# A change to a kernel

A Trainium2 kernel in raw Bass. Each change is traced through the code before it is run; then its result is given, and at the end why.

## The inputs

From the reference program:

~~~python
kernel_name = 'mk_cond_resid_d2_seqx_r4_ab7e6a'
_drawn_inputs = setup_inputs
def setup_inputs(seed: int=0):
    np.random.seed(seed)
    _w = jnp.asarray
    def _rec_inputs():
        import jax
        import jax.numpy as jnp
        _rk = jax.random.key(seed)
        x = -0.000125 + 0.9999 * jax.random.normal(jax.random.fold_in(_rk, 1), (8, 256, 256), jnp.float32)
        _lenS = 256 - jax.random.randint(jax.random.fold_in(_rk, 7), (8,), 0, max(1, 256 // 4) + 1, jnp.int32)
        _lenS2 = 256 - jax.random.randint(jax.random.fold_in(_rk, 8), (8,), 0, max(1, 256 // 4) + 1, jnp.int32)
        cond_1024 = -0.00493535 + 1.00056 * jax.random.normal(jax.random.fold_in(_rk, 11), (8, 256), jnp.float32)
        return (x, cond_1024)
    x, cond_1024 = _rec_inputs()
    def _L0_cond_setup():
        import jax, jax.numpy as jnp
        import numpy as np
        N, T, D, H = (64, 128, 256, 256)
        key = jax.random.key(seed)
        k1, k2, k3, k4 = jax.random.split(key, 4)
        x = jax.random.normal(k1, (N, T, D), dtype=jnp.float32)
        h0 = jax.random.normal(k2, (N, H), dtype=jnp.float32)
        Wx = jax.random.normal(k3, (D, H), dtype=jnp.float32) / np.sqrt(D)
        Wh = jax.random.normal(k4, (H, H), dtype=jnp.float32) / np.sqrt(H)
        b = jnp.zeros((H,), dtype=jnp.float32)
        return {'x': x, 'h0': h0, 'Wx': Wx, 'Wh': Wh, 'b': b}
    _L0_cond_all = _L0_cond_setup()
    _L0_cond_in = {k: v for k, v in _L0_cond_all.items() if k in ('Wx', 'Wh', 'b')}
    del _L0_cond_all
    def _L1_cond_setup():
        import jax, jax.numpy as jnp
        import numpy as np
        import math
        D = 256
        H = 256
        key = jax.random.key(seed)
        k1, k2, k3, k4 = jax.random.split(key, 4)
        x = jax.random.normal(k1, (64, 128, D), dtype=jnp.float32)
        h0 = jax.random.normal(k2, (64, H), dtype=jnp.float32)
        Wx = jax.random.normal(k3, (D, 4 * H), dtype=jnp.float32) / math.sqrt(D)
        Wh = jax.random.normal(k4, (H, 4 * H), dtype=jnp.float32) / math.sqrt(H)
        b = jnp.zeros((4 * H,), dtype=jnp.float32)
        return {'x': x, 'h0': h0, 'Wx': Wx, 'Wh': Wh, 'b': b}
    _L1_cond_all = _L1_cond_setup()
    _L1_cond_in = {k: v for k, v in _L1_cond_all.items() if k in ('Wx', 'Wh', 'b')}
    del _L1_cond_all
    return {'x': x, 'cond_1024': cond_1024, 'L0_cond_Wx': _L0_cond_in['Wx'], 'L0_cond_Wh': _L0_cond_in['Wh'], 'L0_cond_b': _L0_cond_in['b'], 'L1_cond_Wx': _L1_cond_in['Wx'], 'L1_cond_Wh': _L1_cond_in['Wh'], 'L1_cond_b': _L1_cond_in['b']}
def setup_inputs(seed=0):
    import zlib
    import numpy as np
    out = dict(_drawn_inputs(seed))
    spreads = {'L0_cond_b': (0.0, 0.1), 'L1_cond_b': (0.0, 0.285)}
    factors = {}
    for name, (base, spread) in spreads.items():
        noise = np.random.default_rng([zlib.crc32(name.encode()), seed]).standard_normal(out[name].shape)
        drawn = base * np.exp(spread * noise) if base else spread * noise
        out[name] = jnp.asarray(drawn.astype(out[name].dtype))
    for name, factor in factors.items():
        out[name] = (out[name] * factor).astype(out[name].dtype)
    return out
~~~

## The kernel

This version passes the check below.

~~~python
import concourse.bass as bass
from concourse import mybir
from contextlib import ExitStack
BATCH, T, D = 8, 256, 256
GATES = 4
TILES, LANES = 4, 32
HALVES = D // (TILES * LANES)
F = HALVES * LANES
PHASES = LANES // BATCH
GROUPS = T // PHASES
BLOCKS = GATES * HALVES
RING = 2
STEPS = RING * PHASES
LEAD = 2
LOOP_GROUPS = GROUPS - 2 * RING
def two_layer_program(nc, x, cond, rnn_wx_d, rnn_wh_d, rnn_b_d, lstm_wx_d, lstm_wh_d, lstm_b_d, out):
    fp32 = mybir.dt.float32
    ALU = mybir.AluOpType
    TANH = mybir.ActivationFunctionType.Tanh
    COPY = mybir.ActivationFunctionType.Copy
    ctx = ExitStack()
    with ctx:
        def sbuf(name, shape):
            return ctx.enter_context(nc.sbuf_tensor(name, shape, fp32))
        def sem(name):
            return ctx.enter_context(nc.semaphore(name))
        rnn_wx = sbuf("rnn_wx", [128, HALVES, TILES, F])
        rnn_wh = sbuf("rnn_wh", [128, HALVES, TILES, F])
        lstm_wx = sbuf("lstm_wx", [128, HALVES, TILES, GATES * F])
        lstm_wh = sbuf("lstm_wh", [128, HALVES, TILES, GATES * F])
        rnn_b = sbuf("rnn_b", [128, TILES, F])
        lstm_b = sbuf("lstm_b", [128, TILES, GATES * F])
        ones = sbuf("ones", [128, LANES])
        x_down = sbuf("x_down", [128, GROUPS, HALVES, LANES])
        cond_down = sbuf("cond_down", [128, HALVES, BATCH])
        x_in = sbuf("x_in", [128, RING, HALVES, LANES])
        x1_in = sbuf("x1_in", [128, RING, HALVES, LANES])
        rnn_h = sbuf("rnn_h", [128, STEPS, HALVES, LANES])
        lstm_h = sbuf("lstm_h", [128, PHASES, HALVES, LANES])
        rnn_z = sbuf("rnn_z", [128, HALVES, LANES])
        lstm_z = sbuf("lstm_z", [128, BLOCKS, LANES])
        gates = sbuf("gates", [128, BLOCKS + HALVES, BATCH])
        terms = sbuf("terms", [128, 2 * HALVES, BATCH])
        tanh_c = sbuf("tanh_c", [128, HALVES, BATCH])
        y_down = sbuf("y_down", [128, RING, HALVES, LANES])
        rnn_acc = [ctx.enter_context(nc.psum_tensor(f"rnn_acc{r}", [128, 512], fp32)) for r in range(RING)]
        lstm_acc = [ctx.enter_context(nc.psum_tensor(f"lstm_acc{r}", [128, 512], fp32)) for r in range(RING)]
        x_loaded = sem("x_loaded")
        x_rest_loaded = sem("x_rest_loaded")
        cond_loaded = sem("cond_loaded")
        rnn_wx_loaded = sem("rnn_wx_loaded")
        rnn_wh_loaded = sem("rnn_wh_loaded")
        lstm_wx_loaded = sem("lstm_wx_loaded")
        lstm_wh_loaded = sem("lstm_wh_loaded")
        rnn_b_loaded = sem("rnn_b_loaded")
        lstm_b_loaded = sem("lstm_b_loaded")
        stored = [sem(f"stored{r}") for r in range(RING)]
        bias_zeroed = sem("bias_zeroed")
        ones_ready = sem("ones_ready")
        rnn_h_zeroed = sem("rnn_h_zeroed")
        lstm_h_zeroed = sem("lstm_h_zeroed")
        lstm_b_scaled = sem("lstm_b_scaled")
        lstm_wx_scaled = sem("lstm_wx_scaled")
        lstm_wh_scaled = sem("lstm_wh_scaled")
        rnn_z_ready = sem("rnn_z_ready")
        rnn_z_turned = sem("rnn_z_turned")
        rnn_h_ready = sem("rnn_h_ready")
        x1_ready = sem("x1_ready")
        lstm_z_ready = sem("lstm_z_ready")
        lstm_z_turned = sem("lstm_z_turned")
        gates_ready = sem("gates_ready")
        terms_ready = sem("terms_ready")
        c_ready = sem("c_ready")
        tanh_c_ready = sem("tanh_c_ready")
        lstm_h_ready = sem("lstm_h_ready")
        y_ready = sem("y_ready")
        x_in_ready = sem("x_in_ready")
        FIRST_X = RING + 1
        def cols(p):
            return slice(BATCH * (p % PHASES), BATCH * (p % PHASES + 1))
        block = ctx.enter_context(nc.Block())
        @block.sync
        def _(sp):
            sp.dma_start(x_down[:, 0:FIRST_X], x[:, 0:FIRST_X]).then_inc(x_loaded, 16)
            sp.dma_start(rnn_wx[:], rnn_wx_d).then_inc(rnn_wx_loaded, 16)
            sp.dma_start(rnn_wh[:], rnn_wh_d).then_inc(rnn_wh_loaded, 16)
            sp.wait_ge(bias_zeroed, 2)
            sp.dma_start(rnn_b[0:1], rnn_b_d).then_inc(rnn_b_loaded, 16)
            sp.dma_start(lstm_b[0:1], lstm_b_d).then_inc(lstm_b_loaded, 16)
            sp.dma_start(x_down[:, FIRST_X:GROUPS], x[:, FIRST_X:GROUPS]).then_inc(x_rest_loaded, 16)
            def store(g, r):
                sp.wait_ge(y_ready, g * PHASES + PHASES)
                sp.dma_start(out[:, bass.ds(g, 1)], y_down[:, r:r + 1]).then_inc(stored[r], 16)
            with sp.Fori(0, GROUPS // RING) as n:
                for r in range(RING):
                    store(n * RING + r, r)
            for r in range(RING):
                sp.wait_ge(stored[r], 16 * GROUPS // RING)
        @block.gpsimd
        def _(pool):
            nc.gpsimd.memset(rnn_b[:], 0.0).then_inc(bias_zeroed, 1)
            nc.gpsimd.memset(lstm_b[:], 0.0).then_inc(bias_zeroed, 1)
            def add_x1(g, r, p, slot):
                nc.gpsimd.tensor_tensor(x1_in[:, r, :, cols(p)],
                                        x_down[:, bass.ds(g, 1), :, cols(p)].rearrange("q o k c -> q (o k) c"),
                                        rnn_h[:, slot, :, cols(p + 1)], ALU.add).then_inc(x1_ready, 1)
            def copy_x(g, r):
                nc.gpsimd.tensor_copy(x_in[:, r], x_down[:, bass.ds(g, 1)].rearrange("q o k c -> q (o k) c")) \
                    .then_inc(x_in_ready, 1)
            def period(g, r, rnn=True, next_x=True):
                for p in range(PHASES):
                    if rnn:
                        pool.wait_ge(rnn_h_ready, (g + LEAD) * PHASES + p + 2)
                        pool.wait_ge(y_ready, g * PHASES + p + 1)
                        add_x1(g + LEAD, r, p, (PHASES * r + p + 1) % STEPS)
                    if next_x and p == 0:
                        copy_x(g + LEAD + 1, (r + LEAD + 1) % RING)
            pool.wait_ge(x_loaded, 16)
            for g in range(LEAD):
                for p in range(PHASES):
                    pool.wait_ge(rnn_h_ready, g * PHASES + p + 2)
                    add_x1(g, g, p, (PHASES * g + p + 1) % STEPS)
            pool.wait_ge(x_rest_loaded, 16)
            with pool.Fori(0, LOOP_GROUPS // RING) as n:
                for r in range(RING):
                    period(n * RING + r, r)
            for g in range(LOOP_GROUPS, GROUPS - LEAD):
                period(g, g % RING, next_x=g + LEAD + 1 < GROUPS)
        @block.scalar
        def _(act):
            act.dma_start(cond_down[:], cond).then_inc(cond_loaded, 16)
            act.dma_start(lstm_wx[:], lstm_wx_d).then_inc(lstm_wx_loaded, 16)
            act.dma_start(lstm_wh[:], lstm_wh_d).then_inc(lstm_wh_loaded, 16)
            act.wait_ge(cond_loaded, 16)
            act.wait_ge(rnn_h_zeroed, 1)
            nc.scalar.activation(rnn_h[:, 0, :, cols(0)], cond_down[:], COPY).then_inc(rnn_h_ready, 1)
            def rnn_tanh(s, r, p):
                slot = (PHASES * r + p + 1) % STEPS
                act.wait_ge(rnn_z_turned, s + 1)
                nc.scalar.activation(rnn_h[:, slot, :, cols(p + 1)], rnn_z[:, :, cols(p)], TANH) \
                    .then_inc(rnn_h_ready, 1)
            def period(g, r, rnn=True):
                for p in range(PHASES):
                    t = g * PHASES + p
                    act.wait_ge(lstm_z_turned, t + 1)
                    nc.scalar.activation(gates[:, 0:BLOCKS], lstm_z[:, :, cols(p)], TANH).then_inc(gates_ready, 1)
                    act.wait_ge(c_ready, t + 2)
                    nc.scalar.activation(tanh_c[:], gates[:, BLOCKS:], TANH, scale=0.5).then_inc(tanh_c_ready, 1)
                    if rnn:
                        rnn_tanh((g + LEAD) * PHASES + p, r, p)
            for s in range(STEPS):
                rnn_tanh(s, s // PHASES, s % PHASES)
            with act.Fori(0, LOOP_GROUPS // RING) as n:
                for r in range(RING):
                    period(n * RING + r, r)
            for g in range(LOOP_GROUPS, GROUPS):
                period(g, g % RING, rnn=g + LEAD < GROUPS)
        @block.vector
        def _(dve):
            nc.vector.memset(rnn_h[:], 0.0).then_inc(rnn_h_zeroed, 1)
            nc.vector.memset(ones[:], 0.0).then_inc(ones_ready, 1)
            dve.wait_ge(ones_ready, 1)
            nc.vector.memset(ones[0:1], 1.0).then_inc(ones_ready, 1)
            nc.vector.memset(lstm_h[:], 0.0).then_inc(lstm_h_zeroed, 1)
            nc.vector.memset(gates[:, BLOCKS:], 0.0).then_inc(c_ready, 1)
            dve.wait_ge(cond_loaded, 16)
            dve.wait_ge(lstm_h_zeroed, 1)
            nc.vector.tensor_scalar(lstm_h[:, 0, :, cols(0)], cond_down[:], 2.0, None, ALU.mult).then_inc(lstm_h_ready, 1)
            def rnn_turn(s, r):
                dve.wait_ge(rnn_z_ready, s + 1)
                nc.vector.transpose(rnn_z[:].rearrange("q k c -> q (k c)"), rnn_acc[r][:, 0:F]).then_inc(rnn_z_turned, 1)
            def scale(w, sigmoid, tanh, signal):
                view = w.rearrange("q (j n) -> q j n", j=TILES)
                nc.vector.tensor_scalar(view[:, :, 0:3 * F], view[:, :, 0:3 * F], sigmoid, None, ALU.mult) \
                    .then_inc(signal, 1)
                if tanh != 1.0:
                    nc.vector.tensor_scalar(view[:, :, 3 * F:], view[:, :, 3 * F:], tanh, None, ALU.mult) \
                        .then_inc(signal, 1)
            def period(n, g, r, rnn=True):
                for p in range(PHASES):
                    t = g * PHASES + p
                    dve.wait_ge(lstm_z_ready, t + 1)
                    nc.vector.transpose(lstm_z[:].rearrange("q k c -> q (k c)"), lstm_acc[r][:, 0:GATES * F]) \
                        .then_inc(lstm_z_turned, 1)
                    dve.wait_ge(gates_ready, t + 1)
                    nc.vector.scalar_tensor_tensor(out=terms[:], in0=gates[:, 0:2 * HALVES], scalar=1.0,
                                                   in1=gates[:, 3 * HALVES:5 * HALVES],
                                                   op0=ALU.add, op1=ALU.mult).then_inc(terms_ready, 1)
                    dve.wait_ge(terms_ready, t + 1)
                    nc.vector.scalar_tensor_tensor(out=gates[:, BLOCKS:], in0=terms[:, HALVES:], scalar=0.5,
                                                   in1=terms[:, 0:HALVES],
                                                   op0=ALU.mult, op1=ALU.add).then_inc(c_ready, 1)
                    dve.wait_ge(tanh_c_ready, t + 1)
                    h = lstm_h[:, (p + 1) % PHASES, :, cols(p + 1)]
                    nc.vector.scalar_tensor_tensor(out=h, in0=gates[:, 2 * HALVES:3 * HALVES], scalar=1.0,
                                                   in1=tanh_c[:], op0=ALU.add, op1=ALU.mult).then_inc(lstm_h_ready, 1)
                    if p == 0:
                        dve.wait_ge(stored[r], n * 16)
                    dve.wait_ge(lstm_h_ready, t + 2)
                    dve.wait_ge(x1_ready, t + 1)
                    nc.vector.scalar_tensor_tensor(out=y_down[:, r, :, cols(p)], in0=h, scalar=0.5,
                                                   in1=x1_in[:, r, :, cols(p)],
                                                   op0=ALU.mult, op1=ALU.add).then_inc(y_ready, 1)
                    if rnn:
                        rnn_turn((g + LEAD) * PHASES + p, r)
            for s in range(STEPS):
                rnn_turn(s, s // PHASES)
                if s == 0:
                    dve.wait_ge(lstm_wx_loaded, 16)
                    for k in range(HALVES):
                        scale(lstm_wx[:, k].rearrange("q j n -> q (j n)"), 0.5, 1.0, lstm_wx_scaled)
                if s == 1:
                    dve.wait_ge(lstm_b_loaded, 16)
                    scale(lstm_b[:].rearrange("q j n -> q (j n)"), 0.5, 1.0, lstm_b_scaled)
                if s == 2:
                    dve.wait_ge(lstm_wh_loaded, 16)
                    for k in range(HALVES):
                        scale(lstm_wh[:, k].rearrange("q j n -> q (j n)"), 0.25, 0.5, lstm_wh_scaled)
            with dve.Fori(0, LOOP_GROUPS // RING) as n:
                for r in range(RING):
                    period(n, n * RING + r, r)
            for g in range(LOOP_GROUPS, GROUPS):
                period(g // RING, g, g % RING, rnn=g + LEAD < GROUPS)
        @block.tensor
        def _(pe):
            def add_product(acc, stationary, moving, start=False):
                m, n = stationary.shape[-1], moving.shape[-1]
                for j in range(TILES):
                    last = nc.tensor.matmul(acc[LANES * j:LANES * j + m, 0:n], stationary, moving[:, j],
                                            start=start, stop=True, skip_group_check=True,
                                            tile_position=(0, LANES * j))
                return last
            def rnn_input(g, r, stationary):
                add_product(rnn_acc[r], ones[:], rnn_b[:], start=True)
                for k in range(HALVES):
                    add_product(rnn_acc[r], stationary[:, k], rnn_wx[:, k])
            def rnn_step(s, r, p):
                slot, m = PHASES * r + p, BATCH * (p + 1)
                pe.wait_ge(rnn_h_ready, s + 1)
                for k in range(HALVES):
                    last = add_product(rnn_acc[r], rnn_h[:, slot, k, 0:m], rnn_wh[:, k])
                last.then_inc(rnn_z_ready, 1)
            def lstm_input(piece, r):
                if piece == 0:
                    add_product(lstm_acc[r], ones[:], lstm_b[:], start=True)
                else:
                    add_product(lstm_acc[r], x1_in[:, r, piece - 1], lstm_wx[:, piece - 1])
            def lstm_step(t, r, p):
                m = BATCH * (p + 1)
                pe.wait_ge(lstm_h_ready, t + 1)
                for k in range(HALVES):
                    last = add_product(lstm_acc[r], lstm_h[:, p, k, 0:m], lstm_wh[:, k])
                last.then_inc(lstm_z_ready, 1)
            def period(g, r, rnn=True, next_rnn=True, next_lstm=True):
                nxt = (r + 1) % RING
                for p in range(PHASES):
                    lstm_step(g * PHASES + p, r, p)
                    if rnn:
                        rnn_step((g + LEAD) * PHASES + p, r, p)
                    if next_lstm and p <= HALVES:
                        if p == 1:
                            pe.wait_ge(x1_ready, (g + 2) * PHASES)
                        lstm_input(p, nxt)
                    if next_rnn and p == PHASES - 1:
                        pe.wait_ge(x_in_ready, g + 1)
                        rnn_input(g + LEAD + 1, nxt, x_in[:, nxt])
            pe.wait_ge(ones_ready, 2)
            pe.wait_ge(rnn_b_loaded, 16)
            pe.wait_ge(x_loaded, 16)
            pe.wait_ge(rnn_wx_loaded, 16)
            rnn_input(0, 0, x_down[:, 0])
            pe.wait_ge(rnn_wh_loaded, 16)
            for s in range(STEPS):
                rnn_step(s, s // PHASES, s % PHASES)
                if s == 0:
                    rnn_input(1, 1, x_down[:, 1])
                if s == PHASES:
                    rnn_input(2, 0, x_down[:, 2])
                    pe.wait_ge(lstm_b_scaled, 1)
                    lstm_input(0, 0)
                    pe.wait_ge(lstm_wx_scaled, HALVES)
                if s == PHASES + 1:
                    pe.wait_ge(x1_ready, PHASES)
                    lstm_input(1, 0)
                    lstm_input(2, 0)
            pe.wait_ge(lstm_wh_scaled, 2 * HALVES)
            with pe.Fori(0, LOOP_GROUPS // RING) as n:
                for r in range(RING):
                    period(n * RING + r, r)
            for g in range(LOOP_GROUPS, GROUPS):
                period(g, g % RING, rnn=g + LEAD < GROUPS, next_rnn=g + LEAD + 1 < GROUPS,
                       next_lstm=g + 1 < GROUPS)
def kernel(x, cond_1024, L0_cond_Wx, L0_cond_Wh, L0_cond_b, L1_cond_Wx, L1_cond_Wh, L1_cond_b):
    import numpy as np
    import concourse.bacc as bacc
    from concourse.bass_utils import run_bass_kernel_spmd
    def down(a, lead):
        return a.reshape(TILES, HALVES, LANES, *a.shape[1:]).swapaxes(1, 2).reshape(TILES * LANES, HALVES, *a.shape[1:])
    def by_tile(w):
        lead = w.shape[:-1]
        return np.moveaxis(w.reshape(*lead, -1, TILES, F), -2, -3).reshape(*lead, TILES, -1)
    def weights(w):
        return by_tile(down(np.asarray(w), 0))
    xt = np.asarray(x).reshape(BATCH, GROUPS, PHASES, D).transpose(3, 1, 2, 0).reshape(D, GROUPS, LANES)
    arrays = {
        "x": down(xt, 0).transpose(0, 2, 1, 3),
        "cond": down(np.asarray(cond_1024).T, 0),
        "rnn_wx": weights(L0_cond_Wx), "rnn_wh": weights(L0_cond_Wh),
        "rnn_b": by_tile(np.asarray(L0_cond_b)[None]),
        "lstm_wx": weights(L1_cond_Wx), "lstm_wh": weights(L1_cond_Wh),
        "lstm_b": by_tile(np.asarray(L1_cond_b)[None]),
    }
    arrays = {f"{name}_dram": np.ascontiguousarray(a) for name, a in arrays.items()}
    nc = bacc.Bacc("TRN2", target_bir_lowering=False, num_devices=1)
    args = [nc.dram_tensor(name, a.shape, mybir.dt.from_np(a.dtype), kind="ExternalInput").ap()
            for name, a in arrays.items()]
    out = nc.dram_tensor("y_dram", (TILES * LANES, GROUPS, HALVES, LANES), mybir.dt.float32, kind="ExternalOutput").ap()
    two_layer_program(nc, *args, out)
    got = run_bass_kernel_spmd(nc, [arrays], core_ids=[0]).results[0]["y_dram"]
    got = got.reshape(TILES, LANES, GROUPS, HALVES, PHASES, BATCH).transpose(5, 2, 4, 0, 3, 1)
    return np.ascontiguousarray(got.reshape(BATCH, T, D))
~~~

## The check

Each version is built for the chip and then run in the instruction-level simulator with its race detector on. The run must end, and the outputs must be finite and agree with the reference within bounds. A version can fail by a data race, a semaphore race, a deadlock, NaN or inf, wrong values, a read of memory that it has not written, or a refusal by the build. The simulator fills memory that was never written with NaN and refuses most reads of bytes that still belong to an earlier tile.

## Change 1, to the kernel above

~~~diff
--- before.py
+++ after.py
@@ -75,7 +75,7 @@
         lstm_h_ready = sem("lstm_h_ready")
         y_ready = sem("y_ready")
         x_in_ready = sem("x_in_ready")
-        FIRST_X = RING + 1
+        FIRST_X = LEAD + 1
         def cols(p):
             return slice(BATCH * (p % PHASES), BATCH * (p % PHASES + 1))
         block = ctx.enter_context(nc.Block())
@@ -100,10 +100,10 @@
         def _(pool):
             nc.gpsimd.memset(rnn_b[:], 0.0).then_inc(bias_zeroed, 1)
             nc.gpsimd.memset(lstm_b[:], 0.0).then_inc(bias_zeroed, 1)
-            def add_x1(g, r, p, slot):
-                nc.gpsimd.tensor_tensor(x1_in[:, r, :, cols(p)],
-                                        x_down[:, bass.ds(g, 1), :, cols(p)].rearrange("q o k c -> q (o k) c"),
-                                        rnn_h[:, slot, :, cols(p + 1)], ALU.add).then_inc(x1_ready, 1)
+            def add_x1(x_group, r, p):
+                nc.gpsimd.tensor_tensor(x1_in[:, r, :, cols(p)], x_group[:, :, cols(p)],
+                                        rnn_h[:, (PHASES * r + p + 1) % STEPS, :, cols(p + 1)],
+                                        ALU.add).then_inc(x1_ready, 1)
             def copy_x(g, r):
                 nc.gpsimd.tensor_copy(x_in[:, r], x_down[:, bass.ds(g, 1)].rearrange("q o k c -> q (o k) c")) \
                     .then_inc(x_in_ready, 1)
@@ -112,14 +112,15 @@
                     if rnn:
                         pool.wait_ge(rnn_h_ready, (g + LEAD) * PHASES + p + 2)
                         pool.wait_ge(y_ready, g * PHASES + p + 1)
-                        add_x1(g + LEAD, r, p, (PHASES * r + p + 1) % STEPS)
+                        add_x1(x_in[:, r], r, p)
                     if next_x and p == 0:
                         copy_x(g + LEAD + 1, (r + LEAD + 1) % RING)
             pool.wait_ge(x_loaded, 16)
             for g in range(LEAD):
                 for p in range(PHASES):
                     pool.wait_ge(rnn_h_ready, g * PHASES + p + 2)
-                    add_x1(g, g, p, (PHASES * g + p + 1) % STEPS)
+                    add_x1(x_down[:, g], g, p)
+            copy_x(LEAD, 0)
             pool.wait_ge(x_rest_loaded, 16)
             with pool.Fori(0, LOOP_GROUPS // RING) as n:
                 for r in range(RING):
@@ -262,7 +263,7 @@
                             pe.wait_ge(x1_ready, (g + 2) * PHASES)
                         lstm_input(p, nxt)
                     if next_rnn and p == PHASES - 1:
-                        pe.wait_ge(x_in_ready, g + 1)
+                        pe.wait_ge(x_in_ready, g + 2)
                         rnn_input(g + LEAD + 1, nxt, x_in[:, nxt])
             pe.wait_ge(ones_ready, 2)
             pe.wait_ge(rnn_b_loaded, 16)
@@ -275,7 +276,7 @@
                 if s == 0:
                     rnn_input(1, 1, x_down[:, 1])
                 if s == PHASES:
-                    rnn_input(2, 0, x_down[:, 2])
+                    rnn_input(LEAD, 0, x_down[:, LEAD])
                     pe.wait_ge(lstm_b_scaled, 1)
                     lstm_input(0, 0)
                     pe.wait_ge(lstm_wx_scaled, HALVES)
~~~

### Trace

1. The diff in order.
- `FIRST_X = LEAD + 1`: the split of the `x_down` load.
- `add_x1(x_group, r, p)`: its x operand becomes a parameter, and the `rnn_h` slot is computed inside.
- Loop `add_x1(x_in[:, r], r, p)`: Pool now reads the `x_in` ring instead of `x_down`.
- Prologue `add_x1(x_down[:, g], g, p)`, then the new `copy_x(LEAD, 0)`, which writes `x_in[:, 0]` and increments `x_in_ready`.
- PE: `pe.wait_ge(x_in_ready, g + 2)` in place of `g + 1`.
- PE: `rnn_input(LEAD, 0, x_down[:, LEAD])` in place of the literal 2.

2. Constants: GROUPS=64, PHASES=4, HALVES=2, RING=2, LEAD=2, STEPS=8, LOOP_GROUPS=60. `FIRST_X` is 3 before and after, so the first DMA still carries groups 0..2. `rnn_input(LEAD, ...)` is the same call as before. The new `copy_x(2, 0)` reads group 2, covered by `pool.wait_ge(x_loaded, 16)`. These hunks close.

3. Shapes and slots. `x_in[:, r]` and `x_down[:, g]` are both [128, 2, 32]; `[:, :, cols(p)]` gives [128, 2, 8], matching the `rnn_h` and `x1_in` slices. All operands are fp32 SBUF on GpSimd, which is legal. In the prologue r equals g, so `(PHASES * r + p + 1) % STEPS` gives 1..4 for g=0 and 5, 6, 7, 0 for g=1, as before.

4. Does slot r hold group g+2 in period g? Period g copies group g+3 into `(r + 3) % 2`, the other slot.
- Period 0 reads slot 0, group 2, from the new prologue copy; it then copies group 3 to slot 1.
- Period 1 reads slot 1, group 3, and copies group 4 to slot 0.
- Period 30 reads slot 0, group 32, copied in period 29.
- Period 60 reads slot 0, group 62, and copies group 63 to slot 1.
- Period 61 reads slot 1, group 63, with `next_x` false because 64 < 64 fails.
The values are right if the accesses are ordered.

5. Count of `x_in_ready`. The prologue copy makes 1; the copy in period g makes g+2. PE in period 0 waits for 2, which is group 3; in period 30 for 32; in period 60 for 62. The total is 1 + 61 = 62. `next_rnn` is false from g=61. All increments come from one queue, and the wait value matches the copy needed. There is no deadlock: the copy in period g needs `rnn_h_ready >= 4g+10`, whose recurrent step s=4g+8 is issued at p=0 of period g, before the PE wait at p=3. Before that, `y_ready >= 4g+1` needs x1 for step 4g, added two groups earlier. This closes.

6. Is a loop copy complete before Pool reads it back? The copy of group g+3 in period g is read by `add_x1` in period g+1, p=0. Pool first waits for `rnn_h_ready >= (g+3)*4 + 2`. That increment is ACT's tanh for s=4(g+3), after DVE's turn, after PE's `rnn_step` for that s. PE issued it after `pe.wait_ge(x_in_ready, g + 2)`, which is met only by this copy's completion. So the loop RAW is ordered through PE, DVE and ACT.

7. Does the same chain order the new prologue copy? `copy_x(LEAD, 0)` takes the count to 1. The first reader is `add_x1(x_in[:, 0], 0, 0)`. Between them Pool has three waits:
- `x_rest_loaded >= 16`: a DMA that depends on `bias_zeroed`, not on the copy.
- `rnn_h_ready >= 10`: the tanh of s=8. PE's input for group 2 came from `x_down[:, LEAD]`, not `x_in`, so no wait on `x_in_ready` stands before s=8. PE's first such wait is at p=3 of period 0, for value 2.
- `y_ready >= 1`: DVE's output at t=0, which needs `x1_ready >= 1`, from a Pool add issued before the copy.
None of these observes the copy's increment, nor that of any later Pool instruction. No Pool instruction with an observed completion lies between the copy and the add.

8. Is Pool's program order enough for this RAW? The Trainium skill's GPSIMD page says that completion gates what waits on the semaphore and does not hold back the next Pool instruction; a core goes on when its share is done. Its warning is about partitions written by a different core. Here partition q is both written and read by the same core, so the listed hazard does not strictly apply. The page does not state, however, that a core's pushed writes have landed before its next read; completion is described as the write block's drained signal. The kernel's own style waits on same-engine producers: `dve.wait_ge(ones_ready, 1)`, `dve.wait_ge(terms_ready, t + 1)`, `dve.wait_ge(lstm_h_zeroed, 1)`. Elapsed time between copy and add is long, but an ordering check does not go by elapsed time. The suspicion stays open: write of `x_in[:, 0]`, read of `x_in[:, 0]`, same queue, no wait.

9. WAR on the ring. `copy_x(4, 0)` in period 1 overwrites what `add_x1` of period 0, p=3 read. Pool waits there for `rnn_h_ready >= 14` and `y_ready >= 5`; the latter needs `x1_ready >= 5`, while that read raised the count to 12. PE waits for 12 only at p=1 of period 1, after s=12. So this too rests on Pool's queue order, with one add between. Each core reads its share before it starts the later write to the same partitions, so this is milder than step 8. PE's old read of slot 0 (group 4's predecessor) needs no extra wait: period 0 read group 2 from `x_down`, and later reads by `rnn_input(g+1)` precede recurrent steps already observed through `rnn_h_ready`.

10. Other places. `x1_in[:, r]` keeps its `y_ready` wait, which also follows PE's consumption for that step. `copy_x(3, 1)` comes after `x_rest_loaded`. The reads of `rnn_h` keep the wait `p + 2`. No PSUM access or allocation changed.

11. Weighing. Values, slots, counts and liveness all hold. The one exposed access is the first loop add's read of `x_in[:, 0]` after `copy_x(LEAD, 0)`, which no wait orders on any schedule; the later copies are covered only because PE waits for them. The same-core partition mapping is the argument for passing; the absence of any completion wait between write and read is the argument against, and it is the stronger one. The forecast is a data race on `x_in` slot 0 between two Pool instructions.

Verdict before the run: it fails with a data race (chance of passing: 36 in 100).

### Result

The version failed with a data race.

~~~text
RaceCondition: Single-core race (core 0)
READ(x_in) without proper synchronization with prior op WRITE(x_in) which is Pool instruction #16, but this READ is only synchronized with Pool instructions through #11.
Prior Instruction I-113 :  PL TensorCopy out=[dt.float32@x_in_set:[[128, 128], [1, 64]]] in=[dt.float32@x_down_set+128:[[4096, 128], [1, 64]]]  update:S[x_in_ready]++1
Current Instruction I-134 :  PL TensorTensor wait:S[y_ready]>=R[Pool_tmp_131] out=[dt.float32@x1_in_set:[[128, 128], [32, 2], [1, 8]]] in=[dt.float32@x_in_set:[[128, 128], [32, 2], [1, 8]], dt.float32@rnn_h_set+72:[[512, 128], [32, 2], [1, 8]]] op=AluOpType.add  update:S[x1_ready]++1
~~~

## Trying a fix

Step 7 found it: `I-113`, Pool #16, is `copy_x(LEAD, 0)`; `I-134` is the loop's first `add_x1(x_in[:, r], r, p)`, synchronized only through #11. A Pool wait for `x_in_ready` at 1 supplies the missing completion; step 6's chain already covers later copies.

~~~diff
--- before.py
+++ after.py
@@ -122,4 +122,5 @@
                     add_x1(x_down[:, g], g, p)
             copy_x(LEAD, 0)
+            pool.wait_ge(x_in_ready, 1)
             pool.wait_ge(x_rest_loaded, 16)
             with pool.Fori(0, LOOP_GROUPS // RING) as n:
~~~

The copy alone raises `x_in_ready` to 1, so the wait orders its write before every loop read. Its input is already loaded, so it cannot deadlock; later increments follow the wait, and PE's counts stay the same. The remaining risk is step 9: `copy_x(4, 0)` overwrites bytes that an earlier Pool add read, ordered only by Pool's queue. Both instructions start at partition 0, so each core reads before it writes, and a pass is likely. Chance of passing: 88 in 100.

The patched version failed with a data race.

~~~text
RaceCondition: Single-core race (core 0)
WRITE(x_in) without proper synchronization with prior op READ(x_in) which is Pool instruction #19, but this WRITE is only synchronized with Pool instructions through #18.
Prior Instruction I-151 :  PL TensorTensor wait:S[y_ready]>=R[Pool_tmp_148] out=[dt.float32@x1_in_set+8:[[128, 128], [32, 2], [1, 8]]] in=[dt.float32@x_in_set+8:[[128, 128], [32, 2], [1, 8]], dt.float32@rnn_h_set+144:[[512, 128], [32, 2], [1, 8]]] op=AluOpType.add  update:S[x1_ready]++1
Current Instruction I-179 :  PL TensorCopy out=[dt.float32@x_in_set:[[128, 128], [1, 64]]] in=[dt.float32@x_down_set:R[Pool_tmp_186][[4096, 128], [1, 64]]]  update:S[x_in_ready]++1
~~~

### A second try, on top of the first

The first fault is gone, and the overwrite of step 9 that it hid now shows. `I-151`, Pool #19, is period 0's p=1 add reading `x_in[:, 0]`; `I-179` is period 1's `copy_x(4, 0)`, synchronized only through #18, the copy of group 3. Change 1 made Pool a reader of the ring but left the copy at p=0. There `rnn_h_ready >= 14` proves s=12, which PE issues at p=0, before its p=1 wait for `x1_ready >= 12`. The copy needs proof that all of period 0's adds finished. At p=2, `rnn_h_ready >= 16` proves s=14, issued after that PE wait, and 12 counts those adds. In general s=4g+10 follows `x1_ready >= 4g+8`. At p=1, s=4g+9 is still issued before the wait, so p=2 is the earliest place.

~~~diff
--- before.py
+++ after.py
@@ -114,5 +114,5 @@
                         pool.wait_ge(y_ready, g * PHASES + p + 1)
                         add_x1(x_in[:, r], r, p)
-                    if next_x and p == 0:
+                    if next_x and p == 2:
                         copy_x(g + LEAD + 1, (r + LEAD + 1) % RING)
             pool.wait_ge(x_loaded, 16)
~~~

At p=2 Pool has observed PE's wait for every add of the previous period, so the overwrite follows all reads of its slot. The copy still precedes PE's p=3 wait for `g + 2`, and its own needs come from p=2 steps issued earlier, so no cycle forms. Reads in the next period keep step 6's chain, and the counts stay the same. A further hidden fault is the remaining risk, and it looks small. Chance of passing: 91 in 100.

The patched version passed the check.

The run confirms both edits together: the wait for the prologue copy's count and the later loop copy cure the two unordered pairs that the messages report, though it was not run on a chip. `if next_x and p == 2:` was not tested alone. It gives up the copy's freedom to start at p=0. The second cause's "p=2 is the earliest place" holds only for the existing waits; an added `x1_ready` wait on Pool could also order the overwrite.

## Why change 1 failed

The rule that decides the first race comes from its message: Pool queue order does not synchronize a read with an earlier Pool write. The second message adds the rule for the reverse order: a Pool write needs proof that the earlier Pool read of those bytes has finished. When no wait has observed that Pool instruction or a later one, and no explicit drain of Pool stands between, there is no such proof, however many other instructions stand between.

In the original kernel Pool's adds read `x_down` after its load waits, and only PE read `x_in`, behind `x_in_ready`. So Pool neither read back its own copies nor overwrote bytes that its own adds had read.

Harm on a chip is unclear for both pairs: the operands start at partition 0, so the same core handles each partition. The warning on the Trainium skill's GPSIMD page is about partitions that a different core wrote.

The trace in hindsight. Steps 7 and 8 decided the first race, naming the exact pair. The message's "through #11" is the fourth prologue add, proven by PE's earlier `pe.wait_ge(x1_ready, PHASES)`; the copy is #16. Step 9 is false in "later reads by `rnn_input(g+1)`": the call is `rnn_input(g + LEAD + 1, nxt, x_in[:, nxt])`, group g+3. It is also false in "period 0 read group 2 from `x_down`": PE does that in its prologue, at `if s == PHASES:`. Step 11 is false in "The one exposed access": the period 0 adds at p=1 to 3 also read slot 0 with nothing that proves the prologue copy, and step 9's overwrite is exposed too.

The results settle the doubts of steps 8 and 9 for the checker, not for a chip. Step 9 called its overwrite "milder", but the run after the first try reported it. The slot 0 reads of period 0 are `x1_ready` counts 9 to 12. At the old place of the copy only count 9 was proven, by way of PE's wait for `x_in_ready` 2, so 10 to 12 were open. The patched version has all four proven before the copy.

To carry over. When a Pool instruction starts to read a buffer that Pool itself writes, check each write, the prologue one included, for a wait that proves its completion before the read, and each read for proof that it has finished before the next overwrite. A chain through another engine that covers the loop's copies may not cover the first.
